# A change to a kernel

A Trainium2 kernel in Tile. Each change is traced through the code before it is run; then its result is given, and at the end why.

## The inputs

From the reference program:

~~~python
kernel_name = 'mk_cond_seq_d4_seqx_r4_95fc21'
~~~

The reference program's inputs, by name, type and shape:

~~~text
x: float32 [8, 512, 256]
itok_B_34_63: int32 [8]
fside_Bx16xSxS_0: float32 [8, 16, 512, 512]
itok_B_0_15: int32 [8]
condB_theta: float32 [8]
condB_phi: float32 [8]
mask_Bx1xSxS_bk0: bool [8, 1, 512, 512]
L0_cond_W_ada: float32 [256, 512]
L0_cond_b_ada: float32 [512]
L0_cond_Wq: float32 [256, 256]
L0_cond_bq: float32 [256]
L0_cond_Wk: float32 [256, 256]
L0_cond_bk: float32 [256]
L0_cond_Wv: float32 [256, 256]
L0_cond_bv: float32 [256]
L0_cond_Wo: float32 [256, 256]
L0_cond_bo: float32 [256]
L0_cond_W1: float32 [256, 1024]
L0_cond_b1: float32 [1024]
L0_cond_W2: float32 [1024, 256]
L0_cond_b2: float32 [256]
L0_cond_g2: float32 [256]
L0_cond_beta2: float32 [256]
L1_cond_down_W: float32 [64, 256]
L1_cond_down_b: float32 [64]
L1_cond_up_W: float32 [256, 64]
L1_cond_up_b: float32 [256]
L1_cond_expert_W: float32 [16, 64, 64]
L1_cond_expert_b: float32 [16, 64]
L1_cond_domain_emb: float32 [16, 64]
L1_cond_ln_gamma: float32 [256]
L1_cond_ln_beta: float32 [256]
L3_cond_down_W: float32 [64, 256]
L3_cond_down_b: float32 [64]
L3_cond_up_W: float32 [256, 64]
L3_cond_up_b: float32 [256]
L3_cond_expert_W: float32 [16, 64, 64]
L3_cond_expert_b: float32 [16, 64]
L3_cond_domain_emb: float32 [16, 64]
L3_cond_ln_gamma: float32 [256]
L3_cond_ln_beta: float32 [256]
~~~

## The kernel

This version passes the check below.

~~~python
from contextlib import ExitStack
import numpy as np
import concourse.bass as bass
import concourse.tile as tile
from concourse import mybir
from concourse.masks import make_identity
from concourse._compat import with_exitstack
F32 = mybir.dt.float32
BF16 = mybir.dt.bfloat16
I32 = mybir.dt.int32
U32 = mybir.dt.uint32
AF = mybir.ActivationFunctionType
ALU = mybir.AluOpType
AX = mybir.AxisListType
P = 128
B, S, D, H, HD, FF = 8, 512, 256, 16, 16, 1024
NT = S // P
NC = D // P
NG = H // 4
NF = FF // P
A, E = 64, 16
A1 = A + 1
AW = A + 2
EPS = 1e-5
MASKED = -1e30
ROUND = 12582912.0
TWO_PI_HI = 6.28125
TWO_PI_LO = 0.0019353071795864769
PI_IN = 3.1415925
C_BQ, C_BK, C_B1, C_G2, C_BETA2, C_DB, C_FREQ, N_COLS = 0, 4, 8, 16, 18, 20, 22, 23
R_ADA, R_BV, R_BO, R_B2, R_UPB, R_GAM, R_BET, N_ROWS = 0, 2, 3, 4, 5, 7, 9, 11
@with_exitstack
def conditioned_sequence_kernel(
    ctx: ExitStack,
    tc: tile.TileContext,
    x: bass.AP,
    bias: bass.AP,
    mask: bass.AP,
    steps: bass.AP,
    domain: bass.AP,
    angles: bass.AP,
    cols_in: bass.AP,
    rows_in: bass.AP,
    w_ada: bass.AP,
    w_q: bass.AP,
    w_k: bass.AP,
    w_v: bass.AP,
    w_o: bass.AP,
    w_1: bass.AP,
    w_2: bass.AP,
    down_w: bass.AP,
    up_w: bass.AP,
    experts: bass.AP,
    out: bass.AP,
):
    nc = tc.nc
    PSUM = bass.MemoryType.PSUM
    const = ctx.enter_context(tc.tile_pool(name="const", bufs=1))
    seq = ctx.enter_context(tc.tile_pool(name="seq", bufs=2))
    att = ctx.enter_context(tc.tile_pool(name="att", bufs=2))
    small = ctx.enter_context(tc.tile_pool(name="small", bufs=4))
    ps_sc = ctx.enter_context(tc.tile_pool(name="ps_sc", bufs=4, space=PSUM))
    ps_pt = ctx.enter_context(tc.tile_pool(name="ps_pt", bufs=2, space=PSUM))
    ps_bg = ctx.enter_context(tc.tile_pool(name="ps_bg", bufs=2, space=PSUM))
    ctx.enter_context(tc.manual_schedule(engines={mybir.EngineType.PE}))
    def load_x(b):
        res = seq.tile([P, NT, D], F32, tag="res", name=f"res_{b}", bufs=3)
        nc.sync.dma_start(res, x[b].rearrange("(t p) d -> p t d", p=P))
        return res
    def load_mask(b):
        m8 = seq.tile([P, NT, S], mybir.dt.uint8, tag="m8", name=f"m8_{b}", bufs=1)
        nc.sync.dma_start(m8, mask[b].rearrange("(t p) k -> p t k", p=P))
        return m8
    def load_bias(u):
        b, g, qt = u
        t = att.tile([P, 4, S], F32, tag="bias", name=f"bias_{b}_{g}_{qt}", bufs=2)
        nc.sync.dma_start(
            t,
            bias[b, 4 * g : 4 * g + 4, qt * P : (qt + 1) * P, :].rearrange("h p k -> p h k"),
        )
        return t
    cols = const.tile([P, N_COLS], F32, tag="cols", name="cols")
    nc.sync.dma_start(cols, cols_in)
    steps_i = const.tile([P, B], I32, tag="steps_i", name="steps_i")
    nc.sync.dma_start(steps_i, steps.partition_broadcast(P))
    ang = const.tile([P, 3 * B], F32, tag="ang", name="ang")
    nc.sync.dma_start(ang[:, B:], angles.partition_broadcast(P))
    dom_i = const.tile([A, B], I32, tag="dom_i", name="dom_i")
    nc.sync.dma_start(dom_i, domain.partition_broadcast(A))
    res_first = load_x(0)
    first = att.tile([P, 3, NC, 2 * D], F32, tag="pT", name="first_weights")
    nc.scalar.dma_start(first[:, 0], w_ada.rearrange("(c p) n -> p c n", p=P))
    nc.scalar.dma_start(first[:, 1], w_q.rearrange("(c p) n -> p c n", p=P))
    nc.scalar.dma_start(first[:, 2], w_k.rearrange("(c p) n -> p c n", p=P))
    b_ada = const.tile([B, 2, D], F32, tag="b_ada", name="b_ada")
    nc.sync.dma_start(
        b_ada.rearrange("p r d -> p (r d)"), rows_in[: 2 * D].partition_broadcast(B)
    )
    bqk2 = const.tile([P, 8], F32, tag="bqk2", name="bqk2")
    nc.gpsimd.memset(bqk2, 0.0)
    for j in range(4):
        nc.sync.dma_start(bqk2[32 * j + HD : 32 * j + 32, :], cols_in[32 * j : 32 * j + HD, 0:8])
    rows3 = const.tile([P, 3, D], F32, tag="rows3", name="rows3")
    nc.sync.dma_start(
        rows3.rearrange("p r d -> p (r d)"),
        rows_in[R_BV * D : (R_B2 + 1) * D].partition_broadcast(P),
    )
    wv = const.tile([P, NC, D], F32, tag="wv", name="wv")
    nc.scalar.dma_start(wv, w_v.rearrange("(c p) n -> p c n", p=P))
    m8_first = load_mask(0)
    wo = const.tile([P, NC, D], F32, tag="wo", name="wo")
    wo_rows = w_o.rearrange("(c m e) n -> m e c n", c=NC, e=32)
    for m in range(8):
        nc.scalar.dma_start(wo[HD * m : HD * (m + 1)], wo_rows[m, :HD])
    w1 = const.tile([P, NC, FF], F32, tag="w1", name="w1")
    nc.scalar.dma_start(w1, w_1.rearrange("(c p) n -> p c n", p=P))
    w2 = const.tile([P, NF, D], F32, tag="w2", name="w2")
    nc.scalar.dma_start(w2, w_2.rearrange("(c p) n -> p c n", p=P))
    rows4 = const.tile([P, 4, D], F32, tag="rows4", name="rows4")
    nc.scalar.dma_start(
        rows4.rearrange("p r d -> p (r d)"),
        rows_in[R_GAM * D : (R_BET + 2) * D].partition_broadcast(P),
    )
    wd = const.tile([P, 2, NC, A], F32, tag="wd", name="wd")
    nc.scalar.dma_start(wd, down_w.rearrange("l (c p) a -> p l c a", p=P))
    wu = const.tile([A1, 2, D], F32, tag="wu", name="wu")
    nc.scalar.dma_start(wu[:A], up_w.rearrange("l a d -> a l d"))
    nc.scalar.dma_start(
        wu[A:A1].rearrange("p l d -> p (l d)"), rows_in[None, R_UPB * D : (R_UPB + 2) * D]
    )
    ident = const.tile([P, P], F32, tag="ident", name="ident")
    make_identity(nc, ident)
    ident16 = const.tile([P, P], BF16, tag="ident16", name="ident16")
    nc.vector.tensor_copy(ident16, ident)
    neg_half = const.tile([P, NT], F32, tag="neg_half", name="neg_half")
    nc.gpsimd.memset(neg_half, -0.5)
    halves = const.tile([P, 2], F32, tag="halves", name="halves")
    id4 = ident.rearrange("p (j u d) -> p u j d", u=2, d=HD)
    for u in range(2):
        nc.vector.tensor_reduce(halves[:, u : u + 1], id4[:, u], AX.XY, ALU.add)
    nc.vector.tensor_scalar(halves, halves, 1.0 / float(np.sqrt(HD)), None, ALU.mult)
    bk = const.tile([P, NC], F32, tag="bk", name="bk")
    nc.vector.tensor_tensor(
        bk,
        cols[:, C_BK : C_BK + NG].rearrange("p (c u) -> p c u", u=2)[:, :, 0],
        bqk2[:, 4:8].rearrange("p (c u) -> p c u", u=2)[:, :, 1],
        ALU.add,
    )
    wq = const.tile([P, NC, NC, P], F32, tag="wq", name="wq")
    wk = const.tile([P, NC, NC, P], F32, tag="wk", name="wk")
    for n, w in ((1, wq), (2, wk)):
        for k in range(NC):
            for c in range(NC):
                src = first[:, n, k, c * 2 * P : (c + 1) * 2 * P]
                src = src.rearrange("p (u j e) -> p u j e", u=2, e=32)[:, :, :, :HD]
                dst = w[:, k, c, :].rearrange("p (j u d) -> p u j d", u=2, d=HD)
                nc.gpsimd.tensor_copy(dst, src)
    v_pads = []
    for i in range(2):
        v_pad = const.tile([P, NT, H, 32], F32, tag=f"v_pad{i}", name=f"v_pad{i}")
        nc.gpsimd.memset(v_pad, 0.0)
        nc.gpsimd.memset(v_pad[:, :, :, HD : HD + 1], 1.0)
        v_pads.append(v_pad)
    hids = []
    for l in range(2):
        hid = const.tile([A1, S], F32, tag=f"hid{l}", name=f"hid{l}")
        nc.gpsimd.memset(hid[A:A1, :], 1.0)
        hids.append(hid)
    BV, BO, B2 = 0, 1, 2
    def row_nt(t, r):
        return t[:, r : r + 1, :].to_broadcast([P, NT, D])
    nc.vector.tensor_scalar(b_ada[:, 0, :], b_ada[:, 0, :], 1.0, None, ALU.add)
    b1s = const.tile([P, NF], F32, tag="b1s", name="b1s")
    nc.vector.tensor_scalar(b1s, cols[:, C_B1 : C_B1 + NF], 0.851, None, ALU.mult)
    stepf = small.tile([P, B], F32, tag="stepf", name="stepf", bufs=1)
    nc.vector.tensor_copy(stepf, steps_i)
    nc.vector.tensor_scalar(
        ang[:, :B], stepf, 40.0, cols[:, C_FREQ : C_FREQ + 1], ALU.mult, ALU.mult
    )
    turns = small.tile([P, 3 * B], F32, tag="turns", name="turns", bufs=1)
    nc.vector.tensor_scalar(turns, ang, float(1.0 / (2.0 * np.pi)), None, ALU.mult)
    nc.vector.tensor_scalar(turns, turns, ROUND, ROUND, ALU.add, ALU.subtract)
    red = small.tile([P, 3 * B], F32, tag="red", name="red", bufs=1)
    nc.vector.scalar_tensor_tensor(red, turns, -TWO_PI_HI, ang, ALU.mult, ALU.add)
    nc.vector.scalar_tensor_tensor(red, turns, -TWO_PI_LO, red, ALU.mult, ALU.add)
    nc.vector.tensor_scalar(red, red, PI_IN, -PI_IN, ALU.min, ALU.max)
    sn = const.tile([P, 3 * B], F32, tag="sn", name="sn")
    nc.scalar.activation(sn, red, AF.Sin)
    cs = const.tile([P, 3 * B], F32, tag="cs", name="cs")
    nc.scalar.activation(cs, red, AF.Sin, scale=0.5)
    nc.vector.tensor_tensor(cs, cs, cs, ALU.mult)
    nc.vector.tensor_scalar(cs, cs, -2.0, 1.0, ALU.mult, ALU.add)
    emb = const.tile([P, NC, B], F32, tag="emb", name="emb")
    for c, t in enumerate((sn, cs)):
        sg = small.tile([P, B], F32, tag="sg", name=f"sg_{c}", bufs=2)
        nc.scalar.activation(sg, t[:, :B], AF.Sigmoid)
        nc.vector.tensor_tensor(emb[:, c, :], sg, t[:, :B], ALU.mult)
    ps = ps_bg.tile([B, 2 * D], F32, tag="bg", name="p_ada")
    for c in range(NC):
        nc.tensor.matmul(
            ps, emb[:, c, :], first[:, 0, c, :], start=(c == 0), stop=(c == NC - 1)
        )
    ada = const.tile([B, 2 * D], F32, tag="ada", name="ada")
    nc.vector.tensor_tensor(ada, ps, b_ada.rearrange("p r d -> p (r d)"), ALU.add)
    ada_rows = tc.dram_tile([B, 2 * D], F32, name="ada_rows")
    nc.sync.dma_start(ada_rows, ada)
    rc = const.tile([P, B, 4], F32, tag="rc", name="rc")
    rs = const.tile([P, B, 4], F32, tag="rs", name="rs")
    for j in range(2):
        a = slice((j + 1) * B, (j + 2) * B)
        for i in range(2):
            nc.vector.tensor_copy(rc[:, :, 2 * j + i], cs[:, a])
        nc.vector.tensor_copy(rs[:, :, 2 * j], sn[:, a])
        nc.vector.tensor_scalar(rs[:, :, 2 * j + 1], sn[:, a], -1.0, None, ALU.mult)
    def layernorm(dst, src, name):
        st = small.tile([P, NT, 6], F32, tag="st", name=f"st_{name}", bufs=2)
        mv = small.tile([P, NT, 2], F32, tag="mv", name=f"mv_{name}", bufs=2)
        for t in range(NT):
            nc.vector.bn_stats(st[:, t, :], src[:, t, :])
            nc.vector.bn_aggr(mv[:, t, :], st[:, t, :])
        rstd = small.tile([P, NT], F32, tag="rstd", name=f"rstd_{name}", bufs=2)
        nc.gpsimd.tensor_scalar(rstd, mv[:, :, 1], EPS, 1.0, ALU.add, ALU.mult)
        nc.gpsimd.tensor_tensor(rstd, rstd, neg_half, ALU.pow)
        for t in range(NT):
            nc.vector.tensor_scalar(
                dst[:, t, :], src[:, t, :], mv[:, t, 0:1], rstd[:, t : t + 1],
                ALU.subtract, ALU.mult,
            )
    def transposed(dst, src, name, scale=None, shift=None):
        for c in range(NC):
            ps = ps_bg.tile([P, S], F32, tag="bg", name=f"pT_{name}_{c}")
            for t in range(NT):
                nc.tensor.transpose(
                    ps[:, t * P : (t + 1) * P], src[:, t, c * P : (c + 1) * P], ident
                )
            if scale is None:
                nc.scalar.copy(dst[:, c, :], ps)
            else:
                nc.vector.tensor_scalar(
                    dst[:, c, :], ps, cols[:, scale + c : scale + c + 1],
                    cols[:, shift + c : shift + c + 1], ALU.mult, ALU.add,
                )
            yield 0.44, (1 if c == NC - 1 else 0)
    def new_xT(name):
        return seq.tile([P, NC, S], F32, tag="xT", name=f"xT_{name}", bufs=2)
    def token_matmuls(name, pairs, width, done):
        for t2 in range(NT // 2):
            ps = ps_bg.tile([P, 2, width], F32, tag="bg", name=f"p_{name}_{t2}")
            cost = 0.0
            for i in range(2):
                terms = pairs(2 * t2 + i)
                for n, (lhsT, rhs) in enumerate(terms):
                    nc.tensor.matmul(
                        ps[:, i, :], lhsT, rhs, start=(n == 0), stop=(n == len(terms) - 1)
                    )
                    cost += 0.43
            done(slice(2 * t2, 2 * t2 + 2), ps)
            yield cost, 0
    state = {}
    def prepare(b, res=None, m8=None):
        res = load_x(b) if res is None else res
        m8 = load_mask(b) if m8 is None else m8
        mod = seq.tile([P, 2, D], F32, tag="mod", name=f"mod_{b}", bufs=1)
        nc.sync.dma_start(
            mod.rearrange("p r d -> p (r d)"), ada_rows[b].partition_broadcast(P)
        )
        neg = seq.tile([P, NT, S], BF16, tag="neg", name=f"neg_{b}")
        nc.vector.tensor_scalar(neg, m8, MASKED, None, ALU.mult)
        yield 0.0, 1
        layernorm(res, res, f"in_{b}")
        yield 0.0, 1
        nc.gpsimd.tensor_tensor(
            res, res, mod[:, 0:1, :].to_broadcast([P, NT, D]), ALU.mult
        )
        nc.gpsimd.tensor_tensor(res, res, mod[:, 1:2, :].to_broadcast([P, NT, D]), ALU.add)
        yield 0.0, 6
        xT = new_xT(f"in_{b}")
        yield from transposed(xT, res, f"in_{b}")
        nc.gpsimd.tensor_tensor(res, res, row_nt(rows3, BO), ALU.add)
        qz = seq.tile([P, 2, NC, S], F32, tag="qz", name=f"qz_{b}")
        kT = seq.tile([P, NC, S], F32, tag="kT", name=f"kT_{b}")
        for c in range(NC):
            ps = ps_bg.tile([P, S], F32, tag="bg", name=f"p_q_{b}_{c}")
            for k in range(NC):
                nc.tensor.matmul(
                    ps, wq[:, k, c, :], xT[:, k, :], start=(k == 0), stop=(k == NC - 1)
                )
            for u in range(2):
                bcol = cols[:, C_BQ + 2 * c : C_BQ + 2 * c + 1] if u == 0 else (
                    bqk2[:, 2 * c + 1 : 2 * c + 2]
                )
                nc.vector.tensor_scalar(
                    qz[:, u, c, :], ps, bcol, halves[:, u : u + 1], ALU.add, ALU.mult
                )
            yield 1.72, 0
            ps = ps_bg.tile([P, S], F32, tag="bg", name=f"p_k_{b}_{c}")
            for k in range(NC):
                nc.tensor.matmul(
                    ps, wk[:, k, c, :], xT[:, k, :], start=(k == 0), stop=(k == NC - 1)
                )
            nc.scalar.activation(kT[:, c, :], ps, AF.Identity, bias=bk[:, c : c + 1])
            yield 1.72, 0
        v_pad = v_pads[b % 2]
        bv = rows3[:, BV, :].rearrange("p (h d) -> p h d", h=H)
        def add_bv(ts, ps):
            for i in range(2):
                nc.vector.tensor_tensor(
                    v_pad[:, ts.start + i, :, :HD],
                    ps[:, i, :].rearrange("p (h d) -> p h d", h=H), bv, ALU.add,
                )
        yield from token_matmuls(
            f"v_{b}",
            lambda t: [(xT[:, c, t * P : (t + 1) * P], wv[:, c, :]) for c in range(NC)],
            D, add_bv,
        )
        state[b] = (res, neg, qz, kT, v_pad)
    def scores(u, bias_t):
        b, g, qt = u
        c, par = divmod(g, 2)
        _, neg, qz, kT, _ = state[b]
        n = f"{b}_{g}_{qt}"
        qs = slice(qt * P, (qt + 1) * P)
        tiles = []
        for j in range(4):
            sc = ps_sc.tile([P, S], F32, tag="sc", name=f"sc_{n}_{j}")
            nc.tensor.matmul(sc, ident16, neg[:, qt, :], start=True, stop=False)
            tiles.append(sc)
        for j in range(4):
            strip = slice(32 * j, 32 * j + 32)
            nc.tensor.matmul(
                tiles[j], qz[strip, par, c, qs], kT[strip, c, :], start=False, stop=True
            )
        low = small.tile([P, 4], F32, tag="low", name=f"low_{n}")
        dif = []
        for j in range(4):
            d = att.tile([P, S], F32, tag="dif", name=f"dif_{n}_{j}", bufs=8)
            nc.vector.tensor_tensor_reduce(
                d, tiles[j], bias_t[:, j, :], -1.0, 3.0e38, ALU.add, ALU.min, low[:, j : j + 1]
            )
            nc.gpsimd.tensor_scalar(d, d, -1.0, low[:, j : j + 1], ALU.mult, ALU.add)
            dif.append(d)
        return dif
    def turned(u, dif, pT, heads):
        b, g, qt = u
        qs = slice((qt % 2) * P, (qt % 2 + 1) * P)
        for j in heads:
            ps = ps_pt.tile([P, NT, P], F32, tag="pt", name=f"pt_{b}_{g}_{qt}_{j}")
            for kc in range(NT):
                nc.tensor.transpose(ps[:, kc, :], dif[j][:, kc * P : (kc + 1) * P], ident)
            nc.scalar.activation(pT[:, :, j, qs], ps, AF.Exp)
    def values(u, pT):
        b, g, qt = u
        half = qt // 2
        v_pad = state[b][4]
        n = f"{b}_{g}_{half}"
        if g == 0 and half == 0:
            live[b] = seq.tile([P, NT, H, HD], F32, tag="ctx", name=f"ctx_{b}", bufs=1)
        pv = ps_bg.tile([P, 2 * P], F32, tag="bg", name=f"pv_{n}")
        for kc in range(NT):
            for j in range(4):
                nc.tensor.matmul(
                    pv[32 * j : 32 * j + 32, :], v_pad[:, kc, 4 * g + j, :], pT[:, kc, j, :],
                    start=(kc == 0), stop=(kc == NT - 1),
                )
        sb = small.tile([P, 2 * P], F32, tag="pvs", name=f"pvs_{n}", bufs=2)
        nc.scalar.copy(sb, pv)
        return sb
    def normalised(u, sb):
        b, g, qt = u
        half = qt // 2
        n = f"{b}_{g}_{half}"
        ps = ps_bg.tile([P, 2, 4, 32], F32, tag="bg", name=f"pc_{n}")
        for i in range(2):
            nc.tensor.transpose(
                ps[:, i].rearrange("p j e -> p (j e)"), sb[:, i * P : (i + 1) * P], ident
            )
        inv = small.tile([P, 2, 4], F32, tag="inv", name=f"inv_{n}", bufs=2)
        nc.vector.reciprocal(inv, ps[:, :, :, HD])
        nc.vector.tensor_tensor(
            live[b][:, 2 * half : 2 * half + 2, 4 * g : 4 * g + 4, :], ps[:, :, :, :HD],
            inv.unsqueeze(3).to_broadcast([P, 2, 4, HD]), ALU.mult,
        )
    live = {}
    def project(b, res):
        c_rows = live.pop(b).rearrange("p t h d -> p t (h d)")
        cT = new_xT(f"ctx_{b}")
        yield from transposed(cT, c_rows, f"ctx_{b}")
        def add(ts, ps):
            nc.vector.tensor_tensor(res[:, ts, :], ps, res[:, ts, :], ALU.add)
        yield from token_matmuls(
            f"o_{b}",
            lambda t: [(cT[:, c, t * P : (t + 1) * P], wo[:, c, :]) for c in range(NC)],
            D, add,
        )
    def feed_forward(b, res):
        hat = seq.tile([P, NT, D], F32, tag="tmp", name=f"hat_{b}", bufs=1)
        layernorm(hat, res, f"ff_{b}")
        nc.gpsimd.tensor_tensor(res, res, row_nt(rows3, B2), ALU.add)
        yield 0.0, 4
        hT = new_xT(f"ff_{b}")
        yield from transposed(hT, hat, f"ff_{b}", C_G2, C_BETA2)
        for half in range(2):
            hs = slice(half * 2 * P, (half + 1) * 2 * P)
            gT = seq.tile([P, NF, 2 * P], F32, tag="gT", name=f"gT_{b}_{half}", bufs=1)
            for f2 in range(NF // 2):
                ps = ps_bg.tile([P, 2, 2 * P], F32, tag="bg", name=f"p_h_{b}_{half}_{f2}")
                sg = seq.tile([P, 2, 2 * P], F32, tag="sig", name=f"sig_{b}_{half}_{f2}", bufs=1)
                for i in range(2):
                    f = 2 * f2 + i
                    for c in range(NC):
                        nc.tensor.matmul(
                            ps[:, i, :], w1[:, c, f * P : (f + 1) * P], hT[:, c, hs],
                            start=(c == 0), stop=(c == NC - 1),
                        )
                for i in range(2):
                    f = 2 * f2 + i
                    nc.scalar.activation(
                        sg[:, i, :], ps[:, i, :], AF.Tanh, bias=b1s[:, f : f + 1], scale=0.851
                    )
                nc.gpsimd.tensor_scalar(sg, sg, 0.5, 0.5, ALU.mult, ALU.add)
                for i in range(2):
                    f = 2 * f2 + i
                    nc.vector.scalar_tensor_tensor(
                        gT[:, f, :], ps[:, i, :], cols[:, C_B1 + f : C_B1 + f + 1], sg[:, i, :],
                        ALU.add, ALU.mult,
                    )
                yield 1.72, 0
            yield 0.0, 1
            ps = ps_bg.tile([P, 2, D], F32, tag="bg", name=f"p_f_{b}_{half}")
            for i in range(2):
                for f in range(NF):
                    nc.tensor.matmul(
                        ps[:, i, :], gT[:, f, i * P : (i + 1) * P], w2[:, f, :],
                        start=(f == 0), stop=(f == NF - 1),
                    )
                    if f % 4 == 3:
                        yield 1.72, 0
            ts = slice(2 * half, 2 * half + 2)
            nc.vector.tensor_tensor(res[:, ts, :], ps, res[:, ts, :], ALU.add)
        yield 0.0, 1
    def adapter(b, l, res):
        xT = new_xT(f"ad{l}_{b}")
        yield from transposed(xT, res, f"ad{l}_{b}")
        ps = ps_bg.tile([A1, D], F32, tag="bg", name=f"p_eu{l}_{b}")
        nc.tensor.matmul(ps, ewT[l][:, b, :], wu[:, l, :], start=True, stop=True)
        eu = seq.tile([A1, D], F32, tag="eu", name=f"eu{l}_{b}", bufs=1)
        nc.vector.tensor_copy(eu, ps)
        ps = ps_bg.tile([A, S], F32, tag="bg", name=f"p_d{l}_{b}")
        for c in range(NC):
            nc.tensor.matmul(ps, wd[:, l, c, :], xT[:, c, :], start=(c == 0), stop=(c == NC - 1))
        hid = hids[l]
        nc.scalar.activation(hid[:A, :], ps, AF.Gelu, bias=cols[:A, C_DB + l : C_DB + l + 1])
        yield 2.15, 2
        def add(ts, ps):
            nc.vector.tensor_tensor(res[:, ts, :], ps, res[:, ts, :], ALU.add)
        yield from token_matmuls(
            f"u{l}_{b}", lambda t: [(hid[:, t * P : (t + 1) * P], eu)], D, add
        )
        layernorm(res, res, f"ad{l}_{b}")
        nc.gpsimd.tensor_tensor(res, res, row_nt(rows4, l), ALU.mult)
        nc.gpsimd.tensor_tensor(res, res, row_nt(rows4, 2 + l), ALU.add)
        yield 0.0, 1
    def rotate(b, res):
        tmp = seq.tile([P, NT, D], F32, tag="tmp", name=f"rot_{b}", bufs=1)
        n4 = NT * D // 4
        xv = res.rearrange("p t (g e) -> p (t g) e", e=4)
        tv = tmp.rearrange("p t (g e) -> p (t g) e", e=4)
        xs = res.rearrange("p t (g u v) -> p (t g) u v", u=2, v=2)
        tsw = tmp.rearrange("p t (g u v) -> p (t g) u v", u=2, v=2)
        rs2 = rs[:, b : b + 1, :].rearrange("p o (u v) -> p o u v", v=2)
        for v in range(2):
            nc.gpsimd.tensor_tensor(
                tsw[:, :, :, v], xs[:, :, :, 1 - v],
                rs2[:, :, :, v].to_broadcast([P, n4, 2]), ALU.mult,
            )
        nc.gpsimd.tensor_tensor(xv, xv, rc[:, b : b + 1, :].to_broadcast([P, n4, 4]), ALU.mult)
        nc.gpsimd.tensor_tensor(xv, xv, tv, ALU.add)
        yield 0.0, 10
    def finish(b):
        res = state[b][0]
        yield from project(b, res)
        yield from feed_forward(b, res)
        yield from adapter(b, 0, res)
        yield from rotate(b, res)
        yield from adapter(b, 1, res)
        nc.gpsimd.dma_start(out[b].rearrange("(t p) d -> p t d", p=P), res)
    ewT = []
    def gather_experts():
        domf = small.tile([A, B], F32, tag="domf", name="domf", bufs=1)
        nc.vector.tensor_copy(domf, dom_i)
        clip = small.tile([A, B], F32, tag="clip", name="clip", bufs=1)
        nc.vector.tensor_scalar(clip, domf, 0.0, float(E - 1), ALU.max, ALU.min)
        valid = const.tile([A, B], F32, tag="valid", name="valid")
        nc.vector.tensor_tensor(valid, domf, clip, ALU.is_equal)
        invalid = const.tile([A, B], F32, tag="invalid", name="invalid")
        nc.vector.tensor_scalar(invalid, valid, -1.0, 1.0, ALU.mult, ALU.add)
        part_i = small.tile([A, 1], I32, tag="part_i", name="part_i", bufs=1)
        nc.gpsimd.iota(part_i, pattern=[[0, 1]], base=0, channel_multiplier=1)
        part = small.tile([A, 1], F32, tag="part", name="part", bufs=1)
        nc.vector.tensor_copy(part, part_i)
        offs = const.tile([A, B], U32, tag="offs", name="offs")
        nc.vector.tensor_scalar(offs, clip, float(A), part, ALU.mult, ALU.add)
        for l in range(2):
            raw = seq.tile([A, B, AW], F32, tag="tmp", name=f"ew{l}", bufs=1)
            for b in range(B):
                nc.gpsimd.indirect_dma_start(
                    out=raw[:, b, :],
                    out_offset=None,
                    in_=experts[l],
                    in_offset=bass.IndirectOffsetOnAxis(ap=offs[:, b : b + 1], axis=0),
                )
            w = raw[:, :, :A]
            nc.vector.tensor_tensor(w, w, valid.unsqueeze(2).to_broadcast([A, B, A]), ALU.mult)
            keep = seq.tile([A, B, A], F32, tag="sig", name=f"keep{l}", bufs=1)
            for b in range(B):
                nc.vector.tensor_scalar(
                    keep[:, b, :], ident[:A, :A], invalid[:, b : b + 1], None, ALU.mult
                )
            nc.vector.tensor_tensor(w, w, keep, ALU.add)
            t = const.tile([A1, B, A1], F32, tag=f"ewT{l}", name=f"ewT{l}")
            nc.gpsimd.memset(t[A:A1], 0.0)
            nc.gpsimd.memset(t[A:A1, :, A:A1], 1.0)
            nc.vector.tensor_tensor(raw[:, :, A], raw[:, :, A], valid, ALU.mult)
            nc.vector.tensor_tensor(t[:A, :, A], raw[:, :, A], raw[:, :, A + 1], ALU.add)
            ps = ps_bg.tile([A, B, A], F32, tag="bg", name=f"p_ew{l}")
            for b in range(B):
                nc.tensor.transpose(ps[:, b, :], raw[:, b, :A], ident[:A, :A])
            nc.vector.tensor_copy(t[:A, :, :A], ps)
            ewT.append(t)
            yield 0.9, 6
    class Others:
        def __init__(self, gens, per_slot):
            self.gens = [[g, 0] for g in gens]
            self.per_slot, self.slot, self.due, self.put = per_slot, 0, 0.0, 0.0
        def fill(self):
            self.slot += 1
            self.due += self.per_slot
            while self.put < self.due:
                for entry in self.gens:
                    if entry[1] <= self.slot:
                        break
                else:
                    return
                got = next(entry[0], None)
                if got is None:
                    self.gens.remove(entry)
                else:
                    self.put += got[0]
                    entry[1] = self.slot + got[1]
        def flush(self):
            while self.gens:
                entry = self.gens[0]
                if next(entry[0], None) is None:
                    self.gens.remove(entry)
    for _ in prepare(0, res_first, m8_first):
        pass
    units = [(b, g, qt) for b in range(B) for g in range(NG) for qt in range(NT)]
    per_batch = NG * NT
    other = Others([prepare(1), gather_experts()], 0.9)
    difs, pTs, sums = {}, {}, {}
    for n in range(len(units) + 4):
        u = units[n] if n < len(units) else None
        if u is not None:
            if n and n % per_batch == 0:
                other.flush()
            difs[n] = scores(u, load_bias(u))
        other.fill()
        if 0 <= n - 1 < len(units):
            b, g, qt = units[n - 1]
            if qt % 2 == 0:
                pTs[(b, g, qt // 2)] = att.tile(
                    [P, NT, 4, 2 * P], F32, tag="pT", name=f"pT_{b}_{g}_{qt // 2}"
                )
            pT = pTs[(b, g, qt // 2)]
            turned(units[n - 1], difs[n - 1], pT, (0, 1))
        other.fill()
        if 0 <= n - 1 < len(units):
            turned(units[n - 1], difs.pop(n - 1), pT, (2, 3))
        other.fill()
        m = n - 2
        if 0 <= m < len(units) and units[m][2] % 2 == 1:
            b, g, qt = units[m]
            sums[m] = values(units[m], pTs.pop((b, g, qt // 2)))
        m = n - 3
        if 0 <= m < len(units) and units[m][2] % 2 == 1:
            normalised(units[m], sums.pop(m))
            if (m + 1) % per_batch == 0:
                b = units[m][0]
                other.flush()
                other = Others([finish(b)] + ([prepare(b + 2)] if b + 2 < B else []), 1.05)
        other.fill()
    other.flush()
def _laid_out(i):
    f = np.float32
    asf = {k: np.asarray(v) for k, v in i.items()}
    def heads_padded(w):
        p = np.zeros((w.shape[0], H, 32), f)
        p[:, :, :HD] = w.reshape(w.shape[0], H, HD)
        return p.reshape(w.shape[0], H * 32)
    def as_cols(v):
        return v.reshape(-1, P).T
    def padded(v):
        p = np.zeros((P, 1), f)
        p[: v.shape[0], 0] = v
        return p
    L0 = {k[8:]: v for k, v in asf.items() if k.startswith("L0_cond_")}
    Ls = [
        {k[8:]: v for k, v in asf.items() if k.startswith(f"L{n}_cond_")} for n in (1, 3)
    ]
    half = D // 2
    freqs = np.exp(np.arange(half, dtype=f) * f(-np.log(10000.0) / (half - 1))).astype(f)
    cols = np.concatenate(
        [
            as_cols(heads_padded(L0["bq"][None])[0]),
            as_cols(heads_padded(L0["bk"][None])[0]),
            as_cols(L0["b1"]),
            as_cols(L0["g2"]),
            as_cols(L0["beta2"]),
            padded(Ls[0]["down_b"]),
            padded(Ls[1]["down_b"]),
            freqs[:, None],
        ],
        axis=1,
    )
    rows = np.concatenate(
        [L0["b_ada"], L0["bv"], L0["bo"], L0["b2"]]
        + [L[k] for k in ("up_b", "ln_gamma", "ln_beta") for L in Ls]
    )
    experts = []
    for L in Ls:
        t = np.concatenate(
            [
                L["expert_W"].transpose(0, 2, 1),
                L["expert_b"][:, :, None],
                L["domain_emb"][:, :, None],
            ],
            axis=2,
        )
        experts.append(t.reshape(E * A, AW))
    return {
        "x": asf["x"],
        "bias": asf["fside_Bx16xSxS_0"],
        "mask": asf["mask_Bx1xSxS_bk0"].reshape(B, S, S),
        "steps": asf["itok_B_34_63"],
        "domain": asf["itok_B_0_15"],
        "angles": np.concatenate([asf["condB_theta"], asf["condB_phi"]]),
        "cols": cols,
        "rows": rows,
        "w_ada": L0["W_ada"],
        "w_q": heads_padded(L0["Wq"]),
        "w_k": heads_padded(L0["Wk"]),
        "w_v": L0["Wv"],
        "w_o": heads_padded(L0["Wo"].T).T,
        "w_1": L0["W1"],
        "w_2": L0["W2"],
        "down_w": np.stack([L["down_W"].T for L in Ls]),
        "up_w": np.stack([L["up_W"].T for L in Ls]),
        "experts0": experts[0],
        "experts1": experts[1],
    }
def kernel(**inputs):
    import concourse.bacc as bacc
    from concourse.bass_utils import run_bass_kernel_spmd
    nc = bacc.Bacc("TRN2", target_bir_lowering=False, num_devices=1)
    arrays, args = {}, {}
    for name, a in _laid_out(inputs).items():
        a = np.ascontiguousarray(a)
        arrays[f"in_{name}"] = a
        args[name] = nc.dram_tensor(
            f"in_{name}", a.shape, mybir.dt.from_np(a.dtype), kind="ExternalInput"
        ).ap()
    out = nc.dram_tensor("out", (B, S, D), F32, kind="ExternalOutput").ap()
    experts = [args.pop("experts0"), args.pop("experts1")]
    with tile.TileContext(nc) as tc:
        conditioned_sequence_kernel(tc, *args.values(), experts, out)
    r = run_bass_kernel_spmd(nc, [arrays], core_ids=[0])
    return r.results[0]["out"]
~~~

## The check

Each version is built for the chip and then run in the instruction-level simulator with its race detector on. The run must end, and the outputs must be finite and agree with the reference within bounds. A version can fail by a data race, a semaphore race, a deadlock, NaN or inf, wrong values, a read of memory that it has not written, or a refusal by the build. The simulator fills memory that was never written with NaN and refuses most reads of bytes that still belong to an earlier tile. Tile gives a tile its slot at its first write; tiles of one tag take their slots in the order in which the code first writes them, while other ready work may be reordered; a deadlock over slots is found when the kernel is built.

## Change 1, to the kernel above

~~~diff
--- before.py
+++ after.py
@@ -18,6 +18,7 @@
 NC = D // P
 NG = H // 4
 NF = FF // P
+NK = S // 32
 A, E = 64, 16
 A1 = A + 1
 AW = A + 2
@@ -60,8 +61,7 @@
     att = ctx.enter_context(tc.tile_pool(name="att", bufs=2))
     small = ctx.enter_context(tc.tile_pool(name="small", bufs=4))
     ps_sc = ctx.enter_context(tc.tile_pool(name="ps_sc", bufs=4, space=PSUM))
-    ps_pt = ctx.enter_context(tc.tile_pool(name="ps_pt", bufs=2, space=PSUM))
-    ps_bg = ctx.enter_context(tc.tile_pool(name="ps_bg", bufs=2, space=PSUM))
+    ps_bg = ctx.enter_context(tc.tile_pool(name="ps_bg", bufs=4, space=PSUM))
     ctx.enter_context(tc.manual_schedule(engines={mybir.EngineType.PE}))
     def load_x(b):
         res = seq.tile([P, NT, D], F32, tag="res", name=f"res_{b}", bufs=3)
@@ -88,11 +88,11 @@
     dom_i = const.tile([A, B], I32, tag="dom_i", name="dom_i")
     nc.sync.dma_start(dom_i, domain.partition_broadcast(A))
     res_first = load_x(0)
-    first = att.tile([P, 3, NC, 2 * D], F32, tag="pT", name="first_weights")
+    first = att.tile([P, 3, NC, 2 * D], F32, tag="pT", name="first_weights", bufs=3)
     nc.scalar.dma_start(first[:, 0], w_ada.rearrange("(c p) n -> p c n", p=P))
     nc.scalar.dma_start(first[:, 1], w_q.rearrange("(c p) n -> p c n", p=P))
     nc.scalar.dma_start(first[:, 2], w_k.rearrange("(c p) n -> p c n", p=P))
-    b_ada = const.tile([B, 2, D], F32, tag="b_ada", name="b_ada")
+    b_ada = seq.tile([B, 2, D], F32, tag="sig", name="b_ada", bufs=1)
     nc.sync.dma_start(
         b_ada.rearrange("p r d -> p (r d)"), rows_in[: 2 * D].partition_broadcast(B)
     )
@@ -155,17 +155,20 @@
                 src = src.rearrange("p (u j e) -> p u j e", u=2, e=32)[:, :, :, :HD]
                 dst = w[:, k, c, :].rearrange("p (j u d) -> p u j d", u=2, d=HD)
                 nc.gpsimd.tensor_copy(dst, src)
-    v_pads = []
+    v_reps = []
     for i in range(2):
-        v_pad = const.tile([P, NT, H, 32], F32, tag=f"v_pad{i}", name=f"v_pad{i}")
-        nc.gpsimd.memset(v_pad, 0.0)
-        nc.gpsimd.memset(v_pad[:, :, :, HD : HD + 1], 1.0)
-        v_pads.append(v_pad)
-    hids = []
-    for l in range(2):
-        hid = const.tile([A1, S], F32, tag=f"hid{l}", name=f"hid{l}")
-        nc.gpsimd.memset(hid[A:A1, :], 1.0)
-        hids.append(hid)
+        v_rep = const.tile([P, NK + 1, HD + 1, 4], F32, tag=f"v_rep{i}", name=f"v_rep{i}")
+        nc.gpsimd.memset(v_rep[:, NK], 0.0)
+        nc.gpsimd.memset(v_rep[:, :NK, HD, :], 1.0)
+        v_reps.append(v_rep)
+    hid = const.tile([A1, S], F32, tag="hid", name="hid")
+    nc.gpsimd.memset(hid[A:A1, :], 1.0)
+    bqh = const.tile([P, 2, NC], F32, tag="bqh", name="bqh")
+    for u, src in enumerate((cols[:, C_BQ : C_BQ + NG], bqk2[:, :4])):
+        nc.vector.tensor_scalar(
+            bqh[:, u], src.rearrange("p (c u) -> p c u", u=2)[:, :, u], halves[:, u : u + 1],
+            None, ALU.mult,
+        )
     BV, BO, B2 = 0, 1, 2
     def row_nt(t, r):
         return t[:, r : r + 1, :].to_broadcast([P, NT, D])
@@ -200,7 +203,7 @@
         nc.tensor.matmul(
             ps, emb[:, c, :], first[:, 0, c, :], start=(c == 0), stop=(c == NC - 1)
         )
-    ada = const.tile([B, 2 * D], F32, tag="ada", name="ada")
+    ada = seq.tile([B, 2 * D], F32, tag="vc", name="ada", bufs=1)
     nc.vector.tensor_tensor(ada, ps, b_ada.rearrange("p r d -> p (r d)"), ALU.add)
     ada_rows = tc.dram_tile([B, 2 * D], F32, name="ada_rows")
     nc.sync.dma_start(ada_rows, ada)
@@ -222,7 +225,7 @@
         nc.gpsimd.tensor_scalar(rstd, mv[:, :, 1], EPS, 1.0, ALU.add, ALU.mult)
         nc.gpsimd.tensor_tensor(rstd, rstd, neg_half, ALU.pow)
         for t in range(NT):
-            nc.vector.tensor_scalar(
+            nc.gpsimd.tensor_scalar(
                 dst[:, t, :], src[:, t, :], mv[:, t, 0:1], rstd[:, t : t + 1],
                 ALU.subtract, ALU.mult,
             )
@@ -236,9 +239,9 @@
             if scale is None:
                 nc.scalar.copy(dst[:, c, :], ps)
             else:
-                nc.vector.tensor_scalar(
-                    dst[:, c, :], ps, cols[:, scale + c : scale + c + 1],
-                    cols[:, shift + c : shift + c + 1], ALU.mult, ALU.add,
+                nc.scalar.activation(
+                    dst[:, c, :], ps, AF.Identity, bias=cols[:, shift + c : shift + c + 1],
+                    scale=cols[:, scale + c : scale + c + 1],
                 )
             yield 0.44, (1 if c == NC - 1 else 0)
     def new_xT(name):
@@ -256,7 +259,11 @@
                     cost += 0.43
             done(slice(2 * t2, 2 * t2 + 2), ps)
             yield cost, 0
-    state = {}
+    state, masks, negs = {}, {}, {}
+    def negative(b, qt):
+        t = seq.tile([P, S], BF16, tag=f"neg{qt}", name=f"neg_{b}_{qt}", bufs=1)
+        nc.gpsimd.tensor_scalar(t, masks[b][:, qt, :], MASKED, None, ALU.mult)
+        negs[(b, qt)] = t
     def prepare(b, res=None, m8=None):
         res = load_x(b) if res is None else res
         m8 = load_mask(b) if m8 is None else m8
@@ -264,8 +271,7 @@
         nc.sync.dma_start(
             mod.rearrange("p r d -> p (r d)"), ada_rows[b].partition_broadcast(P)
         )
-        neg = seq.tile([P, NT, S], BF16, tag="neg", name=f"neg_{b}")
-        nc.vector.tensor_scalar(neg, m8, MASKED, None, ALU.mult)
+        masks[b] = m8
         yield 0.0, 1
         layernorm(res, res, f"in_{b}")
         yield 0.0, 1
@@ -286,11 +292,9 @@
                     ps, wq[:, k, c, :], xT[:, k, :], start=(k == 0), stop=(k == NC - 1)
                 )
             for u in range(2):
-                bcol = cols[:, C_BQ + 2 * c : C_BQ + 2 * c + 1] if u == 0 else (
-                    bqk2[:, 2 * c + 1 : 2 * c + 2]
-                )
-                nc.vector.tensor_scalar(
-                    qz[:, u, c, :], ps, bcol, halves[:, u : u + 1], ALU.add, ALU.mult
+                nc.scalar.activation(
+                    qz[:, u, c, :], ps, AF.Identity, bias=bqh[:, u, c : c + 1],
+                    scale=halves[:, u : u + 1],
                 )
             yield 1.72, 0
             ps = ps_bg.tile([P, S], F32, tag="bg", name=f"p_k_{b}_{c}")
@@ -300,30 +304,44 @@
                 )
             nc.scalar.activation(kT[:, c, :], ps, AF.Identity, bias=bk[:, c : c + 1])
             yield 1.72, 0
-        v_pad = v_pads[b % 2]
-        bv = rows3[:, BV, :].rearrange("p (h d) -> p h d", h=H)
+        bv = rows3[:, BV, :].rearrange("p (g j d) -> p g d j", g=NG, j=4)
+        v_rows = tc.dram_tile([S, D], F32, name=f"v_rows_{b}")
         def add_bv(ts, ps):
+            vc = seq.tile([P, 2, NG, HD, 4], F32, tag="vc", name=f"vc_{b}_{ts.start}", bufs=1)
             for i in range(2):
                 nc.vector.tensor_tensor(
-                    v_pad[:, ts.start + i, :, :HD],
-                    ps[:, i, :].rearrange("p (h d) -> p h d", h=H), bv, ALU.add,
+                    vc[:, i], ps[:, i, :].rearrange("p (g j d) -> p g d j", g=NG, j=4), bv,
+                    ALU.add,
                 )
+            nc.sync.dma_start(
+                v_rows.rearrange("(t p) f -> p t f", p=P)[:, ts, :],
+                vc.rearrange("p t g d j -> p t (g d j)"),
+            )
         yield from token_matmuls(
             f"v_{b}",
             lambda t: [(xT[:, c, t * P : (t + 1) * P], wv[:, c, :]) for c in range(NC)],
             D, add_bv,
         )
-        state[b] = (res, neg, qz, kT, v_pad)
+        state[b] = (res, v_rows, qz, kT)
+    def load_values(b, g):
+        v_rep = v_reps[(b * NG + g) % 2]
+        src = state[b][1].rearrange("(m k) (g f) -> k m g f", k=32, g=NG)
+        for a in range(4):
+            nc.sync.dma_start(
+                v_rep[32 * a : 32 * a + 32, :NK, :HD, :].rearrange("p m d j -> p m (d j)"),
+                src[:, :, g, :],
+            )
+        return v_rep
     def scores(u, bias_t):
         b, g, qt = u
         c, par = divmod(g, 2)
-        _, neg, qz, kT, _ = state[b]
+        _, _, qz, kT = state[b]
         n = f"{b}_{g}_{qt}"
         qs = slice(qt * P, (qt + 1) * P)
         tiles = []
         for j in range(4):
             sc = ps_sc.tile([P, S], F32, tag="sc", name=f"sc_{n}_{j}")
-            nc.tensor.matmul(sc, ident16, neg[:, qt, :], start=True, stop=False)
+            nc.tensor.matmul(sc, ident16, negs[(b, qt)], start=True, stop=False)
             tiles.append(sc)
         for j in range(4):
             strip = slice(32 * j, 32 * j + 32)
@@ -331,54 +349,58 @@
                 tiles[j], qz[strip, par, c, qs], kT[strip, c, :], start=False, stop=True
             )
         low = small.tile([P, 4], F32, tag="low", name=f"low_{n}")
-        dif = []
+        d = att.tile([P, 4, S], F32, tag="dif", name=f"dif_{n}")
         for j in range(4):
-            d = att.tile([P, S], F32, tag="dif", name=f"dif_{n}_{j}", bufs=8)
             nc.vector.tensor_tensor_reduce(
-                d, tiles[j], bias_t[:, j, :], -1.0, 3.0e38, ALU.add, ALU.min, low[:, j : j + 1]
-            )
-            nc.gpsimd.tensor_scalar(d, d, -1.0, low[:, j : j + 1], ALU.mult, ALU.add)
-            dif.append(d)
-        return dif
-    def turned(u, dif, pT, heads):
-        b, g, qt = u
-        qs = slice((qt % 2) * P, (qt % 2 + 1) * P)
-        for j in heads:
-            ps = ps_pt.tile([P, NT, P], F32, tag="pt", name=f"pt_{b}_{g}_{qt}_{j}")
-            for kc in range(NT):
-                nc.tensor.transpose(ps[:, kc, :], dif[j][:, kc * P : (kc + 1) * P], ident)
-            nc.scalar.activation(pT[:, :, j, qs], ps, AF.Exp)
-    def values(u, pT):
-        b, g, qt = u
-        half = qt // 2
-        v_pad = state[b][4]
-        n = f"{b}_{g}_{half}"
-        if g == 0 and half == 0:
+                d[:, j, :], tiles[j], bias_t[:, j, :], -1.0, 3.0e38, ALU.add, ALU.min,
+                low[:, j : j + 1],
+            )
+            nc.scalar.activation(
+                d[:, j, :], d[:, j, :], AF.Exp, bias=low[:, j : j + 1], scale=-1.0
+            )
+        return d
+    def turned(u, d, pT):
+        qt = u[2]
+        for half in range(2):
+            ks = slice(half * S // 2, (half + 1) * S // 2)
+            nc.vector.transpose(
+                pT[half][:, :, :, qt, :].rearrange("p j m q -> p (j m) q"), d[:, :, ks]
+            )
+    def values(b, g, pT, v_rep):
+        n = f"{b}_{g}"
+        if g == 0:
             live[b] = seq.tile([P, NT, H, HD], F32, tag="ctx", name=f"ctx_{b}", bufs=1)
-        pv = ps_bg.tile([P, 2 * P], F32, tag="bg", name=f"pv_{n}")
-        for kc in range(NT):
-            for j in range(4):
-                nc.tensor.matmul(
-                    pv[32 * j : 32 * j + 32, :], v_pad[:, kc, 4 * g + j, :], pT[:, kc, j, :],
-                    start=(kc == 0), stop=(kc == NT - 1),
-                )
-        sb = small.tile([P, 2 * P], F32, tag="pvs", name=f"pvs_{n}", bufs=2)
-        nc.scalar.copy(sb, pv)
+        pvs = [ps_bg.tile([P, NT, 32], F32, tag="bg", name=f"pv_{n}_{a}") for a in range(4)]
+        v_rows = v_rep.rearrange("p m e j -> p (m e) j")
+        def v_at(m):
+            return slice(m * (HD + 1), m * (HD + 1) + 32)
+        for m in range(NK):
+            half, mm = divmod(m, NK // 2)
+            for a in range(4):
+                strip = slice(32 * a, 32 * a + 32)
+                for j in range(4):
+                    nc.tensor.matmul(
+                        pvs[a][32 * j : 32 * j + 32].rearrange("p t q -> p (t q)"),
+                        v_rows[strip, v_at(m), j],
+                        pT[half][strip, j, mm].rearrange("p t q -> p (t q)"),
+                        start=(m == 0), stop=(m == NK - 1),
+                    )
+        sb = small.tile([P, NT, 4, 32], F32, tag="pvs", name=f"pvs_{n}", bufs=1)
+        for a in range(4):
+            nc.scalar.copy(sb[:, :, a, :], pvs[a])
         return sb
-    def normalised(u, sb):
-        b, g, qt = u
-        half = qt // 2
-        n = f"{b}_{g}_{half}"
-        ps = ps_bg.tile([P, 2, 4, 32], F32, tag="bg", name=f"pc_{n}")
-        for i in range(2):
+    def normalised(b, g, sb):
+        ps = ps_bg.tile([P, NT, 4, 32], F32, tag="bg", name=f"pc_{b}_{g}")
+        for t in range(NT):
             nc.tensor.transpose(
-                ps[:, i].rearrange("p j e -> p (j e)"), sb[:, i * P : (i + 1) * P], ident
-            )
-        inv = small.tile([P, 2, 4], F32, tag="inv", name=f"inv_{n}", bufs=2)
+                ps[:, t].rearrange("p j e -> p (j e)"),
+                sb[:, t].rearrange("p a q -> p (a q)"), ident,
+            )
+        inv = small.tile([P, NT, 4], F32, tag="inv", name=f"inv_{b}_{g}", bufs=2)
         nc.vector.reciprocal(inv, ps[:, :, :, HD])
         nc.vector.tensor_tensor(
-            live[b][:, 2 * half : 2 * half + 2, 4 * g : 4 * g + 4, :], ps[:, :, :, :HD],
-            inv.unsqueeze(3).to_broadcast([P, 2, 4, HD]), ALU.mult,
+            live[b][:, :, 4 * g : 4 * g + 4, :], ps[:, :, :, :HD],
+            inv.unsqueeze(3).to_broadcast([P, NT, 4, HD]), ALU.mult,
         )
     live = {}
     def project(b, res):
@@ -392,6 +414,7 @@
             lambda t: [(cT[:, c, t * P : (t + 1) * P], wo[:, c, :]) for c in range(NC)],
             D, add,
         )
+    opened = [False]
     def feed_forward(b, res):
         hat = seq.tile([P, NT, D], F32, tag="tmp", name=f"hat_{b}", bufs=1)
         layernorm(hat, res, f"ff_{b}")
@@ -434,6 +457,7 @@
                         start=(f == 0), stop=(f == NF - 1),
                     )
                     if f % 4 == 3:
+                        opened[0] = i == 0 or f < NF - 1
                         yield 1.72, 0
             ts = slice(2 * half, 2 * half + 2)
             nc.vector.tensor_tensor(res[:, ts, :], ps, res[:, ts, :], ALU.add)
@@ -444,11 +468,10 @@
         ps = ps_bg.tile([A1, D], F32, tag="bg", name=f"p_eu{l}_{b}")
         nc.tensor.matmul(ps, ewT[l][:, b, :], wu[:, l, :], start=True, stop=True)
         eu = seq.tile([A1, D], F32, tag="eu", name=f"eu{l}_{b}", bufs=1)
-        nc.vector.tensor_copy(eu, ps)
+        nc.scalar.copy(eu, ps)
         ps = ps_bg.tile([A, S], F32, tag="bg", name=f"p_d{l}_{b}")
         for c in range(NC):
             nc.tensor.matmul(ps, wd[:, l, c, :], xT[:, c, :], start=(c == 0), stop=(c == NC - 1))
-        hid = hids[l]
         nc.scalar.activation(hid[:A, :], ps, AF.Gelu, bias=cols[:A, C_DB + l : C_DB + l + 1])
         yield 2.15, 2
         def add(ts, ps):
@@ -547,6 +570,9 @@
                 else:
                     self.put += got[0]
                     entry[1] = self.slot + got[1]
+        def close(self):
+            while opened[0]:
+                self.put += next(self.gens[0][0])[0]
         def flush(self):
             while self.gens:
                 entry = self.gens[0]
@@ -554,40 +580,47 @@
                     self.gens.remove(entry)
     for _ in prepare(0, res_first, m8_first):
         pass
+    for qt in range(NT):
+        negative(0, qt)
     units = [(b, g, qt) for b in range(B) for g in range(NG) for qt in range(NT)]
     per_batch = NG * NT
-    other = Others([prepare(1), gather_experts()], 0.9)
-    difs, pTs, sums = {}, {}, {}
-    for n in range(len(units) + 4):
+    other = Others([prepare(1), gather_experts()], 1.2)
+    difs, pTs, v_groups, sums = {}, {}, {}, {}
+    for n in range(len(units) + 5):
         u = units[n] if n < len(units) else None
         if u is not None:
+            b, g, qt = u
             if n and n % per_batch == 0:
                 other.flush()
             difs[n] = scores(u, load_bias(u))
+            if qt == 0:
+                v_groups[(b, g)] = load_values(b, g)
+            if g == NG - 1 and b + 1 < B:
+                negative(b + 1, qt)
         other.fill()
         if 0 <= n - 1 < len(units):
             b, g, qt = units[n - 1]
-            if qt % 2 == 0:
-                pTs[(b, g, qt // 2)] = att.tile(
-                    [P, NT, 4, 2 * P], F32, tag="pT", name=f"pT_{b}_{g}_{qt // 2}"
-                )
-            pT = pTs[(b, g, qt // 2)]
-            turned(units[n - 1], difs[n - 1], pT, (0, 1))
+            if qt == 0:
+                pTs[(b, g)] = [
+                    att.tile(
+                        [P, 4, NK // 2, NT, 32], F32, tag="pT", name=f"pT_{b}_{g}_{h}", bufs=3
+                    )
+                    for h in range(2)
+                ]
+            turned(units[n - 1], difs.pop(n - 1), pTs[(b, g)])
+        m = n - 2
+        if 0 <= m < len(units) and units[m][2] == NT - 1:
+            b, g, _ = units[m]
+            other.close()
+            sums[m] = values(b, g, pTs.pop((b, g)), v_groups.pop((b, g)))
         other.fill()
-        if 0 <= n - 1 < len(units):
-            turned(units[n - 1], difs.pop(n - 1), pT, (2, 3))
-        other.fill()
-        m = n - 2
-        if 0 <= m < len(units) and units[m][2] % 2 == 1:
-            b, g, qt = units[m]
-            sums[m] = values(units[m], pTs.pop((b, g, qt // 2)))
         m = n - 3
-        if 0 <= m < len(units) and units[m][2] % 2 == 1:
-            normalised(units[m], sums.pop(m))
+        if 0 <= m < len(units) and units[m][2] == NT - 1:
+            b, g, _ = units[m]
+            normalised(b, g, sums.pop(m))
             if (m + 1) % per_batch == 0:
-                b = units[m][0]
                 other.flush()
-                other = Others([finish(b)] + ([prepare(b + 2)] if b + 2 < B else []), 1.05)
+                other = Others([finish(b)] + ([prepare(b + 2)] if b + 2 < B else []), 1.4)
         other.fill()
     other.flush()
 def _laid_out(i):
~~~

### Trace

1. Hunks in order.
- `NK = 16`.
- `ps_pt` removed; `ps_bg` 2 to 4 banks; with `ps_sc` still 8 banks.
- `first`: tag pT, bufs 3. `b_ada` moves to tag sig, `ada` to tag vc, bufs 1.
- `v_pads` become two const `v_rep` [P,17,17,4]; one shared `hid`; new `bqh`.
- layernorm apply moves to GpSimd; scaled `transposed` to ScalarE Identity.
- `negative`: per-qt BF16 tiles on GpSimd; `m8` kept in `masks`.
- q bias through ScalarE; V goes `vc` to DRAM `v_rows` to `load_values`.
- `scores`: one `d` [P,4,S], bufs 2, Exp in place.
- `turned`: VectorE 32×32 transpose into two pT halves.
- `values`: four `pvs` banks, row and column tiles; `normalised` over four qt.
- `opened`/`close`; `eu` copy on ScalarE; new main loop.

2. Are all bytes of `v_rep` written before the read? Rows (m e) number 17·17 = 289. `v_at(15)` is 255..286, inside. `v_rep[:, NK]` is zeroed (rows 272..288), `e=16` is set to 1, and `e<16` comes by DMA for all four partition strips. Every row read is written. Output rows 17..31 hold finite junk from the next m; `normalised` reads only `:HD` and `HD`.

3. Layout. `vc` order (g d j); `src[:, :, g, :]` is [k, m, (d j)], token = 32m+k, matching the destination `p m (d j)`. The Trainium skill, "VectorE: DVE Perf Modes", states that the transpose works on independent 32×32 blocks. So pT[32a+k, j, mm, qt, q] = d[32a+q, j, key 256·half+32mm+k]. The output `(j m)` merges (m step 128, j step 1024 = 8·128). `pvs[a]` gives [32j+e, (t q)] for queries 128t+32a+q; `sb[:, t]` as (a q) gives the query index; transposed it is [query, (j e)]. With low = min(−(s+bias)), Exp(−d+low) = exp(s+bias−max). `bqh` = bias·halves, so ps·h + b·h equals the old (ps+b)·h. The values agree.

4. PSUM in `values`. Row tile a writes its own bank `pvs[a]`; groups j sit in different quadrants, each with `start=(m == 0)`. All four bg slots are needed at once. An open `p_f` tile would hold one while its remaining matmuls stood later in the fixed PE order. `opened` is True at (i=0,f=3), (0,7), (1,3), False at (1,7). After `close`, the final add `res[:, ts] = ps + res` has not yet been emitted: it comes only at the next resume. Does this hold `p_f` past `values`? Its PE work is complete; the add needs only VectorE, and the manual schedule pins PE alone. The `pvs[3]` wait for the slot is released by a VectorE add that waits on nothing in `values`, provided ready VectorE work may be reordered, which it may. `res` writes before it are all earlier. This closes. `gens[0]` is `finish(b)` while it is open.

5. pT slots, bufs 3. `first` takes one and is released after the prologue. Group G's halves hold two slots. In iteration n=5, `turned(unit 4)` writes pT(0,1) half 0 (third slot) and half 1, which needs a slot from group (0,0); `values(0,0)` is emitted directly after in the same iteration (m=3). PE order: scores(5), fill, values. Does PE work before `values` wait on the blocked transpose? scores(5) matmuls need sc slots from unit 4, released by reduces of unit 4 into dif_4. dif_4 needs dif_2's slot, freed by turned(2). Fine. The reduces of unit 5 need dif_3 freed by turned(3), also fine. `values` needs turned(3) only. Half 0 is released after m=7. No cycle, as long as the blocked transpose does not stall the VectorE queue, and slot waits are scheduled around.

6. `v_rep` reuse. `load_values(b,g)` is emitted at qt=0 of group G, n=4G; `values(G−1)` at n=4G+1 uses the other buffer; `values(G−2)` was emitted at 4G−3, before the load. Program-order dependencies are right: load G, values G at 4G+5, load G+2 at 4G+8.

7. `m8`, bufs 1. `prepare(1)` loads m8_1 after `negative(0,·)` releases m8_0. `negative(b+1, qt)` is at n=16b+12..15. `masks[b+1]` is set at the first step of `prepare(b+1)`; that generator is created at n=16(b−1)+18 = 16b+2. `fill` chooses the first ready entry; `finish` yields delays (0.44, 1), so `prepare` is started early. m8_{b+2} loads after n=16b+18, after the negatives of b+1 at 16b+15. `neg{qt}` b+1 follows scores(b,3,qt) in the same iteration. The final `flush` at n=16(b+1) precedes the use of `state`. Closed.

8. Tag sig: `b_ada` is read once by the `ada` add, then released before `keep0`. Tag vc: `ada` released after its DMA; `vc` then chain. `add_bv` for t2=1 waits on the DMA of t2=0 only. One `hid` is used in sequence by adapters 0 and 1. No conflict.

9. SBUF per partition, bytes.
const: cols 92→96, steps 32, ang 96, dom 32, bqk2 32, rows3 3072, wv 2048, wo 2048, w1 8192, w2 8192, rows4 4096, wd 1024, wu 2048, ident 512, ident16 256, neg_half, halves, bk 96, wq 2048, wk 2048, v_rep 2·4640 = 9280, hid 2048, bqh, b1s 64, sn, cs 192, emb 64, rc, rs 256, valid, invalid, offs 96, ewT 2·2080 = 4160. Sum 52128.
seq: res 12288, m8 2048, sig 2048, vc 2048, xT 8192, neg 4096, mod 2048, qz 16384, kT 8192, ctx 4096, tmp 4096, gT 8192, eu 1024 = 74752.
att: pT max(12288, 16384)·3 = 49152, bias 16384, dif 16384 = 81920.
small: stepf 32, turns 96, red 96, sg 64, st 192, mv 64, rstd 64, low 128, pvs 2048, inv 128, domf, clip, part_i, part 128 = 3040.
Total 211840. The Trainium skill, "SBUF — State Buffer", gives about 208 KiB = 212992. Margin about 1 KB. The passing version: const +~13300 (v_pad 16384, hid, b_ada, ada), seq neg 8192 without vc (+2048), pT 32768 (−16384): about 210.7 KB. The new total is about 1 KB larger and fits narrowly.

10. Operand legality. GpSimd layernorm and `negative` touch SBUF only; uint8 to BF16 computes in fp32. ScalarE Identity with pointer scale and bias reads PSUM legally. The matmul stationary operand is fp32, strided by 4, at partitions 32a, including 96 with column tile 96. The VectorE transpose has input dims [4,256] and output [32,32] per partition, differing in shape but equal in count; the Trainium skill does not say whether the builder demands equal shapes.

11. Weighing. No certain fault was found. Remaining risks, by order: the build refusing the transpose shapes or the thin SBUF margin; a slot deadlock around `p_f` or pT half 1. The riskiest new access is `pvs[3]` needing the `p_f` bank, closed by `other.close()` with `opened[0] = i == 0 or f < NF - 1`. The forecast is a pass.

Verdict before the run: it passes the check (chance of passing: 62 in 100).

### Result

The version passed the check. It also gave the right result on a Trainium2 chip.

## Why change 1 passed

A near version read memory that it had not written, or went out of bounds:

~~~text
RuntimeError: Attempt to read data for psum tensor pv_0_0_0_645 (id: 44) accessed memory that's potentially conflicting with
  - p_q_1_1_556 (line 288, id: 32)
~~~

From that version to this one:

~~~diff
--- before.py
+++ after.py
@@ -158,6 +158,7 @@
     v_reps = []
     for i in range(2):
-        v_rep = const.tile([P, NK, HD + 1, 4], F32, tag=f"v_rep{i}", name=f"v_rep{i}")
-        nc.gpsimd.memset(v_rep[:, :, HD, :], 1.0)
+        v_rep = const.tile([P, NK + 1, HD + 1, 4], F32, tag=f"v_rep{i}", name=f"v_rep{i}")
+        nc.gpsimd.memset(v_rep[:, NK], 0.0)
+        nc.gpsimd.memset(v_rep[:, :NK, HD, :], 1.0)
         v_reps.append(v_rep)
     hid = const.tile([A1, S], F32, tag="hid", name="hid")
@@ -328,5 +329,5 @@
         for a in range(4):
             nc.sync.dma_start(
-                v_rep[32 * a : 32 * a + 32, :, :HD, :].rearrange("p m d j -> p m (d j)"),
+                v_rep[32 * a : 32 * a + 32, :NK, :HD, :].rearrange("p m d j -> p m (d j)"),
                 src[:, :, g, :],
             )
@@ -371,4 +372,7 @@
             live[b] = seq.tile([P, NT, H, HD], F32, tag="ctx", name=f"ctx_{b}", bufs=1)
         pvs = [ps_bg.tile([P, NT, 32], F32, tag="bg", name=f"pv_{n}_{a}") for a in range(4)]
+        v_rows = v_rep.rearrange("p m e j -> p (m e) j")
+        def v_at(m):
+            return slice(m * (HD + 1), m * (HD + 1) + 32)
         for m in range(NK):
             half, mm = divmod(m, NK // 2)
@@ -377,6 +381,6 @@
                 for j in range(4):
                     nc.tensor.matmul(
-                        pvs[a][32 * j : 32 * j + HD + 1].rearrange("p t q -> p (t q)"),
-                        v_rep[strip, m, :, j],
+                        pvs[a][32 * j : 32 * j + 32].rearrange("p t q -> p (t q)"),
+                        v_rows[strip, v_at(m), j],
                         pT[half][strip, j, mm].rearrange("p t q -> p (t q)"),
                         start=(m == 0), stop=(m == NK - 1),
~~~

The weakest place is the evacuation in `values`: `nc.scalar.copy(sb[:, :, a, :], pvs[a])` reads all 128 partitions of each `pvs[a]`. The rule comes from the check and the message: most reads of bytes that still belong to an earlier tile are refused, even if the values are discarded later.

In the near version the matmul wrote `pvs[a][32 * j : 32 * j + HD + 1]`, 17 partitions per quadrant. The other 15 per quadrant, 60 of 128, kept the bytes of the previous `bg` tile in that bank. The message names that pair: `pv_0_0_0_645` against `p_q_1_1_556`. It names no instruction; the reader is likely the first ScalarE copy.

This version writes `pvs[a][32 * j : 32 * j + 32]` from `v_rows[strip, v_at(m), j]`, so four values of j cover all 128 partitions. The 32-row window runs 15 rows into block m+1. For m = 15 it spans rows 255..286, past the 272 rows of `NK` blocks. The extra block, zeroed by `nc.gpsimd.memset(v_rep[:, NK], 0.0)`, covers rows 272..288. The surplus outputs are finite, and only `:HD` and `HD` reach `live[b]`.

In the original kernel the zero-filled, 32-wide `v_pad` gave the same cover. The near version on a chip: not run.

The trace in hindsight. Step 2 decided it: the 32-row window is fully written. It never tied that width to the whole-tile copy of `pvs[a]`, and step 11 ranked the `p_f` bank as riskiest instead.

False steps:
- Step 2, "`normalised` reads only `:HD` and `HD`": its transposes read all 128 partitions of `sb[:, t]`; only the reciprocal and multiply are that narrow.
- Step 5, "`values` needs turned(3) only": it also needs turned(0..2), `load_values` and four `bg` slots.
- Step 8, "`b_ada` is read once": twice; the `+1.0` `tensor_scalar` reads it too.

The total 211840 recounts correctly. Steps 4, 5 and 7 assumed scheduling behaviour; step 10 left the transpose shapes open. The result settles these and the SBUF fit.

To carry over. When a change alters the width of a matmul's stationary operand, compare the PSUM partitions it writes with those the evacuating copy reads. If the operand is widened by an overlapping window, check that the last window ends inside written memory.
